# A change to a kernel

A Trainium2 kernel in raw Bass. Each change is traced through the code before it is run; then its result is given, and at the end why.

## The kernel

This version passes the check below. Parts that the changes do not touch are left out, as marked.

~~~python
from contextlib import ExitStack
import concourse.bass as bass
from concourse import mybir
F32, F32R, BF16, I32 = mybir.dt.float32, mybir.dt.float32r, mybir.dt.bfloat16, mybir.dt.int32
ALU = mybir.AluOpType
ACT = mybir.ActivationFunctionType
AX = mybir.AxisListType
P = 128
B, S, D = 4, 512, 512
NH, HD = 16, 32
NP = NH // 2
KT = D // P
TT = S // P
# ... lines 14 to 17 left out
EPS = 1e-5
NEG = -3.0e38
RSQRT_MAGIC = 1597463007.0
# ... lines 21 to 25 left out
class Chain:
    def __init__(self, eng, sem, base=0):
        self.eng, self.sem, self.base, self.n = eng, sem, base, 0
    def tick(self, ins):
        ins.then_inc(self.sem, 1)
        self.n += 1
        return self.n
    def need(self, n=None):
        self.eng.wait_ge(self.sem, self.base + (self.n if n is None else n))
SLOTS, LEAD = 4, 2
NB = 2 * B
def crossed(b):
    return b >= B
# ... lines 39 to 84 left out
def late(b):
    return b >= B - 1
def stored_at(b):
    return 7 if b == NB - 1 else 5 if late(b) and b != B else 4 if b == B else 3
# ... lines 89 to 118 left out
def decoder_layer(nc, xs_dram, xt_dram, ctx_dram, w_self, w_cross, rope_dram, w_nat, w_t, nf_steps, nf_limits,
# ... lines 120 to 162 left out
    with ctx:
        def sb(name, shape, dt):
            return ctx.enter_context(nc.sbuf_tensor(f"att_{name}", shape, dt))
        def sem(name):
            return ctx.enter_context(nc.semaphore(f"att_{name}"))
# ... lines 168 to 199 left out
        stats = sb("stats", [P, TT, 6], F32)
        mv = sb("mean_var", [P, TT, 2], F32)
        nwt = sb("newton", [P, 3, TT], F32)
        nwi = sb("newton_int", [P, TT], I32)
        ident = sb("ident", [P, P], F32)
        ones = sb("ones", [P, HD], F32)
        nsteps = sb("nf_steps", [P, 4 * 32], BF16)
        limits = sb("nf_limits", [P, 8], F32)
        zone = sb("nf_zone", [P, 2288], F32)
        def part(of, at, width, dt=F32):
            v = of[:, at // 4:at // 4 + width * (2 if dt == BF16 else 4) // 4]
            return v.bitcast(BF16) if dt == BF16 else v
        scaln, dqn = part(zone, 0, 264, BF16), part(zone, 528, 264, BF16)
        rec = dqf = part(zone, 1056, 264)
        sc, cen, qs, dq = (part(zone, 2112 + 768 * i, 384, BF16)[0:SB] for i in range(4))
        dq_t = part(zone, 2112, 384, BF16)[0:SB]
        rec_t = qr = part(zone, 5184, 384)[0:SB]
        scal, onesq = part(zone, 6720, 264, BF16), part(zone, 7248, P)
        tot, sumf, meanf = (part(zone, 7760 + 16 * i, 3) for i in range(3))
        mean, amax, qf = (part(zone, 7808 + 16 * i, 6, BF16) for i in range(3))
        ramax, rqf = (part(zone, 7856 + 32 * i, 6)[0:SB] for i in range(2))
        amax, qf = amax[0:SB], qf[0:SB]
        nat3 = [part(t, 0, 2816, BF16) for t in (vv[:, :, :].rearrange("p t c -> p (t c)"), zone)]
        xp = [part(t, 0, PIECE, BF16) for t in (cin, kz)]
        recb = part(kz, 1408, PIECE)
        homes = [(part(kz, 4224, CHUNK, BF16), part(kz, 7040, CW, BF16)),
                 (part(pt, 12288, CHUNK, BF16), part(pt, 15104, CW, BF16))]
        over = [part(zone, 2816 * k, CHUNK, BF16) for k in range(3)]
        wout = part(zone, 8448, CW, BF16)
        def home(u):
            return homes[0 if u < SELF_ROUNDS else 1]
        x0 = [xin[:, :, :], part(pt, 12288, 1024).rearrange("p (k c) -> p k c", k=2)]
        w0 = part(pt, 0, 3072).rearrange("p (k c) -> p k c", k=KT)
        wv0 = stage[:, :].rearrange("p (k c) -> p k c", k=KT)
        wo0 = kz[:, :].rearrange("p (k c) -> p k c", k=KT)
        qsw = part(pt, 12288, 1024).rearrange("p (a c) -> p a c", a=2)
        fx = [(xh, xl), (oh, ol)]
        fxin = pt[:, 2048:4096].rearrange("p (t d) -> p t d", t=TT)
        fraw, fy = (kz2[:, i, :, :] for i in range(2))
        sg, hh = (pt[:, 1024 * i:1024 * i + 1024].rearrange("p (a c) -> p a c", a=2) for i in range(2))
        hhi, hlo = qst[:, 0, :, :], qst[:, 1, :, :]
        E = FF * KT
        EARLY = [(0, 0), (0, 1), (1, 0), (1, 1), (1, 2), (1, 3), (0, 3), (0, 2)]
        two = lambda v: v.rearrange("p a c -> p (a c)")
        PIECES_F = [((wh, wl)[w][:, i, 0:1024], E * w + 1024 * i, 1024, E * (w + 1)) for w, i in EARLY]
        PIECES_F += [(two((kh, kl)[i // 2][:, 2 * (i % 2):2 * (i % 2) + 2, :]), 2 * E + 1024 * i, 1024, 2 * E + 1024 * (i + 1)) for i in range(KT)]
        for w in range(2):
            PIECES_F += [(two((qh, ql)[w][:, 0:2, :]), E * w + 4096, 1024, E * (w + 1)), ((qh, ql)[w][:, 2, :], E * w + 5120, 512, E * (w + 1))]
        PIECES_F += [(to, 2 * E + 512 * f, 512, 3 * E) for f, to in ((8, qh[:, 3, :]), (9, ql[:, 3, :]), (10, w3_last[:, :]))]
        staged = [part(t, 0, 1024, BF16) for t in (cin, rtab[:, 0, :], rtab[:, 1, :])]
        def ffn_weight(w, f, kt):
            at = (wh, wl)[w][:, f // 2, 512 * (f % 2):512 * (f % 2) + 512] if f < 8 else (qh, ql)[w][:, f - 8, :]
            return at[:, P * kt:P * kt + P]
        def ffn_rows(f):
            return (kh, kl)[f // 4][:, f % 4, :] if f < 8 else (qh[:, 3, :], ql[:, 3, :], w3_last[:, :])[f - 8]
        def ffn_piece(w, f):
            if f < 8:
                return (EARLY.index((w, f // 2)) if w < 2 else 2 * KT + f // 2) + 1
            return 3 * KT + (2 * w + (f - 8) // 2 if w < 2 else 4 + f - 8) + 1
        sco = ctx.enter_context(nc.psum_tensor("att_scores", [P, 2, 512], F32))
        stt = ctx.enter_context(nc.psum_tensor("att_scores_T", [P, 2, 1024], F32))
        pv = ctx.enter_context(nc.psum_tensor("att_pv", [P, 2, 512], F32))
        tab_in, const_ok, cst = sem("tab_in"), sem("const_ok"), sem("cst")
        mask_ok, kept = sem("mask_ok"), sem("probs_kept")
        wq_in, wkv_in, wo_in = sem("w_q_in"), sem("w_kv_in"), sem("w_out_in")
        w_hi, w_lo = sem("w_hi_ok"), sem("w_lo_ok")
        x_in, x_hi, x_lo = sem("x_in"), sem("x_hi_ok"), sem("x_lo_ok")
        c_in, c_split = sem("c_in"), sem("c_split")
        swapped, cosine, sine, summed = sem("swapped"), sem("raw_cos"), sem("swapped_sin"), sem("rope_sum")
        hi_ok, lo_ok, cut = sem("raw_hi_ok"), sem("raw_lo_ok"), sem("cross_raw_cut")
        cross_hi = sem("cross_raw_hi")
        stk = [sem(f"stack_in{s}") for s in range(SLOTS)]
        mro = [sem(f"mrow_in{s}") for s in range(SLOTS)]
        sc_full, sc_free = sem("sc_full"), sem("sc_free")
        st_full, st_free = sem("st_full"), sem("st_free")
        out_free = sem("out_free")
# ... lines 276 to 281 stand in the diff
        wv0_in, wv0_hi, wv0_lo, wo0_in, wo0_hi, wo0_lo = (sem(n) for n in (
            "wv0_in", "wv0_hi_ok", "wv0_lo_ok", "wo0_in", "wo0_hi_ok", "wo0_lo_ok"))
        first_in, first_read, first_hi, first_lo = (sem(n) for n in ("first_in", "first_read", "first_hi", "first_lo"))
        q1_swapped, q1_cos, q1_sin, q1_sum, max_free = (sem(n) for n in ("q1_swapped", "q1_cos", "q1_sin", "q1_sum", "max_free"))
        nat_in = [sem(f"nat_in{i}") for i in range(4)]
        scal_ok, tot_ok, rec_ok, scaln_ok, flat_out, sc_in = (sem(n) for n in (
            "scal_ok", "tot_ok", "rec_ok", "scaln_ok", "flat_out", "sc_in"))
        dq_ok, flatq_out, dqn_in, dqf_ok, rec_out, dq_out, nfc_in = (sem(n) for n in (
            "dq_ok", "flatq_out", "dqn_in", "dqf_ok", "rec_out", "dq_out", "nfc_in"))
        piece_in, piece_x = sem("piece_in"), sem("piece_x")
        piece_out = [sem(f"piece_out{i}") for i in range(2)]
        rows4_in, dqb_in, over_act, over_vec = (sem(n) for n in ("rows4_in", "dqb_in", "over_act", "over_vec"))
        dqr_out = [sem(f"dqr_out{i}") for i in range(2)]
        fa_full, fa_free, fb_full, fb_free = (sem(f"ffn_{n}") for n in ("a_full", "a_free", "b_full", "b_free"))
        fw_in, fw_ok = [sem(f"ffn_w_in{i}") for i in range(3)], sem("ffn_w_ok")
        fx_in, fx_hi, fx_lo, fres_in = (sem(f"ffn_{n}") for n in ("x_in", "x_hi", "x_lo", "res_in"))
        h_cut, fy_done, fy_free, f_ln, f_out = (sem(f"ffn_{n}") for n in ("h_cut", "y_done", "y_free", "ln_ok", "out"))
        fy_last = sem("ffn_y_last")
        round_ok, w_out, k1_ok = sem("round_ok"), sem("w_out"), sem("k1_ones")
        block = ctx.enter_context(nc.Block())
        TURN, FTILES = 4, B * FT
        fa, fb = sco, pv
        fpy = stt[:, :, :].rearrange("p a (b c) -> p (a b) c", b=2)
        def fa_use(n, f):
            return n * (FT + 3) + (f if f <= TURN or n == B - 1 else f + 3)
        def fb_use(n, f):
            return n * (FT + 1) + (f if f <= TURN or n == B - 1 else f + 1)
        def fa_turn(n, j):
            return n * (FT + 3) + TURN + 1 + j
        def fb_turn(n):
            return n * (FT + 1) + TURN + 1
        def kept_of(b, p, u):
            return 4 * (pairs(b, p) - pairs(B, 0)) + u + 1
        def wait_freed(eng, unit):
            by = {"out": out_free, "round": round_ok, "max": max_free, "first": first_in}
            eng.wait_ge(by[unit[0]] if unit[0] in by else st_free, FREED[unit])
        def wait_full(eng, unit):
            eng.wait_ge(st_full, AT[unit] + 1)
            return stt[:, AT[unit] % 2, :]
        def probs_of(b, r):
            width = 1536 if crossed(b) else 2048
            return pt[:, width * r:width * r + width]
        def wq_at(b, kt, g):
            return kt, 256 + P * g
        def wk_at(b, kt, g):
            return (g, 0) if crossed(b) else (kt, P * g)
        @block.sync
        def _(sp):
            def load_stacks(b, p):
                s, last = p % SLOTS, ("raw", b, "k0" if p < 4 else "q1")
                before = after(b, p, -SLOTS) if pairs(b, p) >= SLOTS else None
                if before:
                    sp.wait_ge(st_full, AT["exp", *before, 3] + 1)
                for lo in range(2):
                    if b == 0:
                        sp.wait_ge(first_lo if lo else first_hi, 2 if p < 2 else 3 if p < 4 else 5)
                        if p == SLOTS - 1:
                            sp.wait_ge(wv0_lo, 1)
                    elif lo:
                        if crossed(b):
                            sp.wait_ge(cut, CUT.index(last) + 1)
                        else:
                            sp.wait_ge(lo_ok, TURNED.index(last) + 1)
                    elif crossed(b):
                        sp.wait_ge(cross_hi, CUT.index(last) + 1)
                    else:
                        sp.wait_ge(hi_ok, TURNED.index(last) + 1)
                    at = 64 * (p % 2)
                    for row, src in ((64, ql),) if lo else ((0, qh), (32, qh)):
                        sp.dma_start(qst[row:row + HD, s, :, :].bitcast(F32),
                                     src[at:at + 64, p // 2, :].bitcast(F32)).then_inc(stk[s], 16)
# ... lines 353 to 416 left out
            def store(b, part=0, parts=1):
                ts = slice(TT // parts * part, TT // parts * (part + 1))
                sp.wait_ge(ln_ok, b + part + 1)
                sp.dma_start(outs_dram[b // B][b % B].rearrange("(t p) d -> p t d", p=P)[:, ts, :],
                             y[:, ts, :]).then_inc(y_out, 16)
# ... lines 422 to 543 left out
        def _(pool):
# ... lines 545 to 564 left out
            def lo_of_half(j):
                hi, lo, g = ((kh, kl, 0), (qh, ql, 0), (qh, ql, 1), (kh, kl, 1))[j]
                pool.wait_ge(first_hi, j + 1)
                pool.tensor_tensor(lo[:, g, :], rsum[:, j % 2, :], hi[:, g, :].bitcast(F32), ALU.subtract).then_inc(first_lo, 1)
            def lo_of_x(b, h):
                pool.wait_ge(x_hi, x_half(b, h))
                v = slice(2 * h, 2 * h + 2)
                pool.tensor_tensor(xl[:, v, :], xin[:, :, :], xh[:, v, :].bitcast(F32), ALU.subtract).then_inc(x_lo, 1)
# ... lines 573 to 583 left out
            def divide(i):
                pool.wait_ge(piece_in, 48 * (i + 1))
                pool.tensor_tensor(xp[i % 2], xp[i % 2], recb, ALU.mult).then_inc(piece_x, 1)
# ... lines 587 to 589 left out
            def split_turned(unit):
                b, what = unit[1:]
                hi, lo = (qh, ql) if what[0] == "q" else (kh, kl)
                g0 = 2 * int(what[1])
                for p in range(SLOTS):
                    pool.wait_ge(stk[p], STK[b - 1, p + (0 if what == "q0" else 4)])
                pool.wait_ge(summed, TURNED.index(unit) + 1)
                pool.tensor_copy(hi[:, g0:g0 + 2, :], rsum).then_inc(hi_ok, 1)
                pool.wait_ge(hi_ok, TURNED.index(unit) + 1)
                pool.tensor_tensor(lo[:, g0:g0 + 2, :], rsum, hi[:, g0:g0 + 2, :].bitcast(F32),
                                   ALU.subtract).then_inc(lo_ok, 1)
            def rotate(unit):
                u = TURNED.index(unit)
                pool.wait_ge(tab_in, 16)
                if u > 0:
                    pool.wait_ge(lo_ok, u)
                wait_freed(pool, unit)
                cos, sin = (rtab[:, i:i + 1, :].broadcast_to([P, 2, S]) for i in range(2))
                pool.tensor_tensor(rsum, raw[:, :].rearrange("p (a c) -> p a c", a=2), cos, ALU.mult).then_inc(cosine, 1)
                pool.wait_ge(swapped, u + 1)
                pool.wait_ge(cosine, u + 1)
                pool.tensor_tensor(rsw, rsw, sin, ALU.mult).then_inc(sine, 1)
                pool.wait_ge(sine, u + 1)
                pool.tensor_tensor(rsum, rsum, rsw, ALU.add).then_inc(summed, 1)
            def weighed(G):
                pool.wait_ge(o_over, G + 1)
                if G <= 1:
                    pool.wait_ge(scal_ok, 2 + G)
                elif G % KT == 0:
                    pool.wait_ge(st_full, AT["out", G // KT - 1, 1] + 1)
                if G > 0:
                    pool.wait_ge(o_ok, G)
                pool.tensor_tensor(pvr[:, 0, :], pvr[:, 0, :], turn[:, :], ALU.mult).then_inc(o_div, 1)
                pool.wait_ge(o_div, G + 1)
                pool.tensor_copy(oh[:, G % KT, :], pvr[:, 0, :]).then_inc(o_hi, 1)
                pool.wait_ge(o_hi, G + 1)
                pool.tensor_tensor(ol[:, G % KT, :], pvr[:, 0, :], oh[:, G % KT, :].bitcast(F32), ALU.subtract).then_inc(o_ok, 1)
            def lo_of_weights(i, out, whole, hi):
                pool.wait_ge(w_hi, i + 1)
                pool.tensor_tensor(out, whole, hi.bitcast(F32), ALU.subtract).then_inc(w_lo, 1)
            pool.wait_ge(x0_lo, 1)
            load_x(1, 0)
            for j in range(3):
                lo_of_half(j)
            cos, sin = (rtab[:, i:i + 1, :].broadcast_to([P, 2, S]) for i in range(2))
            pool.wait_ge(q1_swapped, 1)
            pool.wait_ge(first_lo, 3)
            pool.tensor_tensor(pvr[:, :, :], pvr[:, :, :], cos, ALU.mult).then_inc(q1_cos, 1)
            pool.tensor_tensor(qsw, qsw, sin, ALU.mult).then_inc(q1_sin, 1)
            pool.wait_ge(q1_cos, 1)
            pool.wait_ge(q1_sin, 1)
            pool.tensor_tensor(pvr[:, :, :], pvr[:, :, :], qsw, ALU.add).then_inc(q1_sum, 1)
            lo_of_half(3)
            pool.wait_ge(first_hi, 5)
            pool.tensor_tensor(ql[:, 2:4, :], pvr[:, :, :], qh[:, 2:4, :].bitcast(F32), ALU.subtract).then_inc(first_lo, 1)
            pool.wait_ge(first_lo, 5)
            def keep_causal(b, p, u):
                h, r = u // 2, u % 2
                at, every = 1536 * r + 1024 * h, (512, 384)[h]
                v = pt[:, at:at + 2 * every].rearrange("p (a c) -> p a c", a=2)[:, :, 0:P]
                wait_freed(pool, ("exp", b, p, u))
                if kept_of(b, p, u) > 1:
                    pool.wait_ge(kept, kept_of(b, p, u) - 1)
                pool.affine_select(out=v, in_=v, compare_op=ALU.is_ge, fill=0.0, base=0,
                                   pattern=[[0, 2], [1, P]], channel_multiplier=-1).then_inc(kept, 1)
            def ffn_convert(k):
                to, at, width, upto = PIECES_F[k]
                pool.wait_ge(fw_in[k % 3], 16 * (k // 3 + 1))
                if k > 0:
                    pool.wait_ge(fw_ok, k)
                if k == 2 * KT - 1:
                    pool.wait_ge(sc_free, unit_of(NB, 0, 0))
                if k == 2 * KT:
                    for p in range(SLOTS):
# ... lines 664 to 669 stand in the diff
                        keep_causal(b, p, 0)
                        keep_causal(b, p, 1)
                        if p in (3, 5):
                            weighed(pairs(b, p) // 2 - 1)
                        if b == B and p in (6, 7):
                            k = slice(2 * (p - 6), 2 * (p - 6) + 2)
# ... lines 676 to 681 stand in the diff
                        for h, src in enumerate((rsw, rsum)):
                            lo_of_weights(h, wl[:, 2 * h:2 * h + 2, 256:768], src, wh[:, 2 * h:2 * h + 2, 256:768])
                    if halved(b, p):
                        n, h = halved(b, p)
                        lo_of_x(n, h)
                        pool.wait_ge(x_lo, x_half(n, h))
                        load_x(n + h, 1 - h)
                    if (b, p) == (0, 0):
                        for h in range(2):
                            k = slice(2 * h, 2 * h + 2)
                            pool.wait_ge(wo0_hi, h + 1)
                            pool.tensor_tensor(wl[:, k, 1024:1536], wo0[:, k, :], wh[:, k, 1024:1536].bitcast(F32), ALU.subtract).then_inc(wo0_lo, 1)
                    if crossed(b + 1) and p in (1, 2):
                        nxt = (b + 1, 1) if p == 1 else (b + 2, 0)
                        pool.wait_ge(st_full, AT["raw", b + 1, f"x{p - 1}"] + 1)
                        if nxt[0] <= NB:
                            load_x(*nxt)
                    if crossed(b + 1) and b + 2 < NB and p == 4:
                        pool.wait_ge(c_split, b + 1 - B + 1)
                        load_context(b + 2)
                    if (b, p) == (B - 1, 5):
                        pool.wait_ge(o_ok, KT * b + 2)
                        pool.wait_ge(st_full, AT["round", SELF_ROUNDS - 1] + 1)
                        pool.wait_ge(round_ok, SELF_ROUNDS)
                        for done in piece_out:
                            pool.wait_ge(done, 8 * PIECES)
                        pool.memset(kst[96:97, 1, :, :].bitcast(F32), -1.0).then_inc(k1_ok, 1)
                        pool.wait_ge(k1_ok, 1)
                    if (b, p) == (B - 1, 3):
                        pool.wait_ge(st_full, AT["raw", B - 1, "v0"] + 1)
                        pool.wait_ge(w_lo, 4)
                        pool.memset(cmask[:, :], 0.0).then_inc(cst, 1)
                        pool.wait_ge(cst, 2)
                        pool.affine_select(out=cmask[:, S - P:S], in_=cmask[:, S - P:S], compare_op=ALU.is_ge, fill=NEG,
                                           base=0, pattern=[[-1, P]], channel_multiplier=1).then_inc(mask_ok, 1)
                        pool.wait_ge(mask_ok, 1)
                    def turn_next():
                        if not crossed(b + 1):
                            for what in made(b + 1, p - 1):
                                if what[0] != "v":
                                    split_turned(("raw", b + 1, what))
                            for what in made(b + 1, p):
                                if what[0] != "v":
                                    rotate(("raw", b + 1, what))
                    if b == 0:
                        turn_next()
                    if (b, p) == (0, 5):
                        pool.wait_ge(wo0_lo, 2)
                        load_piece(0)
                    mine = pieces_of(b, p)
                    for i in mine[0:1]:
                        divide(i)
                        store_piece(i)
                        if i + 1 < PIECES:
                            load_piece(i + 1)
                    if b > 0:
                        turn_next()
                    for i in mine[1:2]:
                        divide(i)
                        store_piece(i)
                        load_piece(i + 1)
                    if (b, p) == (B - 1, 2):
                        lo_of_weights(2, wl[:, :, 0:P], rtab[:, 0, :].rearrange("p (g c) -> p g c", g=KT), wh[:, :, 0:P])
                        lo_of_weights(3, wl[:, 0:2, 768:1024], rtab[:, 1, :].rearrange("p (g c) -> p g c", g=2), wh[:, 0:2, 768:1024])
                        pool.wait_ge(piece_out[0], 8 * PIECES)
                        load_context(B)
                    for k in {3: (0,), 4: (1,), 5: (2, 3), 7: (4, 5)}.get(p, ()) if b == NB - 1 else ():
                        ffn_convert(k)
            weighed(KT * NB - 1)
            for k in range(6, len(PIECES_F)):
                ffn_convert(k)
        @block.tensor
        def _(pe):
# ... lines 755 to 1109 left out
        def _(act):
# ... lines 1111 to 1309 left out
        def _(dve):
            V = nc.vector
            ch = Chain(dve, seq)
            def split_context(b):
# ... lines 1314 to 1316 left out
                ch.tick(V.tensor_copy(chi[:, :], cin[:, :]))
                ch.need()
                V.tensor_tensor(clo[:, :], cin[:, :], chi[:, :].bitcast(F32), ALU.subtract).then_inc(c_split, 1)
            def cut_raw(b, what):
                unit = ("raw", b, what)
                dve.wait_ge(cross_hi, CUT.index(unit) + 1)
                if what[0] == "x":
                    h = int(what[1])
                    V.tensor_tensor(xl[:, :, 256 * h:256 * h + 256].rearrange("p k (i c) -> p i k c", i=2),
                                    raw[:, :].rearrange("p (i k c) -> p i k c", i=2, c=P),
                                    xh[:, :, 256 * h:256 * h + 256].bitcast(F32).rearrange("p k (i c) -> p i k c", i=2),
                                    ALU.subtract).then_inc(cut, 1)
# ... lines 1329 to 1331 left out
                V.tensor_tensor(lo[:, g0:g0 + 2, :], raw[:, :].rearrange("p (a c) -> p a c", a=2),
                                hi[:, g0:g0 + 2, :].bitcast(F32), ALU.subtract).then_inc(cut, 1)
# ... lines 1334 to 1347 left out
            def begin_half(j):
                r, sw, sm = (t[:, j % 2, :] for t in (raw[:, :].rearrange("p (a c) -> p a c", a=2), rsw, rsum))
                dve.wait_ge(first_in, j + 1)
                ch.tick(V.stream_shuffle(sw, r, [i ^ 2 for i in range(32)]))
# ... lines 1352 to 1354 left out
                V.tensor_tensor(sm, r, rtab[:, 0, :], ALU.mult).then_inc(first_read, 1)
            def end_half(j):
                hi, g = ((kh, 0), (qh, 0), (qh, 1), (kh, 1))[j]
                sw, sm = (t[:, j % 2, :] for t in (rsw, rsum))
                ch.need()
                ch.tick(V.tensor_tensor(sw, sw, rtab[:, 1, :], ALU.mult))
                ch.need()
                dve.wait_ge(first_read, j + 1)
                ch.tick(V.tensor_tensor(sm, sm, sw, ALU.add))
                ch.need()
# ... lines 1365 to 1369 left out
            def maxima(b, p, t):
                if crossed(b):
# ... lines 1372 to 1374 left out
                    for r in range(2):
                        dve.wait_ge(sc_full, unit_of(b, p, t) + r + 1)
                        V.tensor_tensor_reduce(out=sco[:, r, 0:width], in0=sco[:, r, 0:width], in1=cmask[:, S - width:S],
                                               scale=1.0, scalar=NEG, op0=ALU.add, op1=ALU.max,
# ... lines 1379 to 1383 left out
            def sums_of(G):
# ... lines 1385 to 1387 left out
                ch.tick(V.transpose(turn[:, :], pvr[:, 1, :]))
                ch.need()
                picked = turn[:, :].rearrange("p (b c) -> p b c", c=32)[:, :, 0]
                for h in range(2):
                    ch.tick(V.reciprocal(rcp[64 * h:64 * h + 64, :], picked[64 - 64 * h:128 - 64 * h, :]))
            def over_sums(G):
                ch.need()
# ... lines 1395 to 1398 left out
            def add_residual(b, k):
                dve.wait_ge(res_in, 16 * TT * (b + 1))
                bank = wait_full(dve, ("out", b, k))
                ch.tick(V.tensor_tensor(y[:, 2 * k, :], bank[:, 0:512], y[:, 2 * k, :], ALU.add))
                V.tensor_tensor(y[:, 2 * k + 1, :], bank[:, 512:1024], y[:, 2 * k + 1, :], ALU.add).then_inc(out_free, 1)
            def moments(b, k):
                ch.need()
                wait_freed(dve, ("out", b, k))
                for t in (2 * k, 2 * k + 1):
                    ch.tick(V.bn_stats(stats[:, t, :], y[:, t, :]))
            def begin_spread(ts, rounds=1):
                lo, hi = ts[0], ts[-1] + 1
                aggregate(V, ch, mv, stats, nwt, ts)
                first_root(V, ch, mv[:, lo:hi, 1], nwt[:, :, lo:hi], nwi[:, lo:hi])
                improve_root(V, ch, nwt[:, :, lo:hi], rounds)
            def end_spread(ts, rounds=2):
                lo, hi = ts[0], ts[-1] + 1
                improve_root(V, ch, nwt[:, :, lo:hi], rounds)
                ch.need()
            def spread(ts):
                begin_spread(ts)
                end_spread(ts)
            def scale_rows(ts, end):
                for t in ts:
                    last = V.tensor_scalar(y[:, t, :], y[:, t, :], mv[:, t, 0:1], nwt[:, 1, t:t + 1],
                                           ALU.subtract, ALU.mult)
                    if t < end:
                        ch.tick(last)
                    else:
                        last.then_inc(ln_ok, 1)
            def layer_norm(ts):
                spread(ts)
                scale_rows(ts, ts[-1])
# ... lines 1432 to 1456 left out
            def reciprocals():
                ch.tick(V.reciprocal(rec, scal))
                ch.need()
# ... lines 1460 to 1462 left out
            def mean_of_scalers():
                dve.wait_ge(st_free, FREED["sums",])
                ch.tick(V.tensor_scalar(mean[:, 0:NW], sumf, 1.0 / NB4, None, ALU.mult))
                ch.need()
                ch.tick(V.tensor_copy(meanf, mean[:, 0:NW]))
            def centre_scalers():
                ch.need()
                dve.wait_ge(sc_in, 16)
                ch.tick(V.tensor_tensor(cen.rearrange("p (w x) -> p w x", w=NW), sc.rearrange("p (w x) -> p w x", w=NW), of_w, ALU.subtract))
                ch.need()
                ch.tick(V.tensor_reduce(amax, six(cen), AX.X, ALU.max, apply_absolute_value=True))
            def scales_of_scalers():
                ch.need()
                ch.tick(V.reciprocal(ramax, amax))
                ch.need()
                ch.tick(V.tensor_scalar(qf, ramax, 128.0, None, ALU.mult))
                ch.need()
                ch.tick(V.reciprocal(rqf, qf))
            def quantise_scalers():
                ch.need()
                ch.tick(V.tensor_tensor(six(qs), six(cen), qf[:, :, None].broadcast_to([SB, 6, 64]), ALU.mult))
                ch.need()
                dve.wait_ge(rec_out, 16 * NW)
                ch.tick(V.tensor_scalar(qr, qs, MAGIC, -MAGIC, ALU.add, ALU.add))
                ch.need()
                ch.tick(V.tensor_scalar(qr, qr, 127.0, -128.0, ALU.min, ALU.max))
                ch.need()
                ch.tick(V.tensor_tensor(six(dq), six(qr), rqf[:, :, None].broadcast_to([SB, 6, 64]), ALU.mult))
                ch.need()
                V.tensor_tensor(dq.rearrange("p (w x) -> p w x", w=NW), dq.rearrange("p (w x) -> p w x", w=NW), of_w, ALU.add).then_inc(dq_ok, 1)
            def order_dequantised():
                dve.wait_ge(dqn_in, 16 * NW)
                for w in range(NW):
                    V.tensor_copy(order_of(dqf, w, False), order_of(dqn, w, True)).then_inc(dqf_ok, 1)
            def exceed(u, k):
                x4, dqb = home(u)
                mine = [j for j in range(4) if j not in scalar_passes(u)]
                if k == mine[0]:
                    dve.wait_ge(rows4_in, 16 * (u + 1))
                    if u == 0:
                        dve.wait_ge(nfc_in, 32)
                        dve.wait_ge(dq_out, 16 * NW)
                if k == 3:
                    dve.wait_ge(over_act, ACT_PASSES[u + 1])
                    dve.wait_ge(over_vec, VEC_PASSES[u + 1] - 1)
                V.tensor_scalar((over + [x4])[k], x4, limits[:, k:k + 1], 2.0, ALU.is_gt, ALU.mult).then_inc(over_vec, 1)
            def exceeds(u, ks):
                for k in ks:
                    if u is not None and k not in scalar_passes(u):
                        exceed(u, k)
            def scale_rounded(u):
                bank = wait_full(dve, ("round", u))
                x4, dqb = home(u)
                base = NF4[0] + sum(STEP[4 * k + h] / 2 for k in scalar_passes(u) for h in range(4))
                dve.wait_ge(dqb_in, 16 * (u + 1))
                if u > 0:
                    dve.wait_ge(w_out, 64 * u)
                V.scalar_tensor_tensor(wout, bank[:, 0:CW], base, dqb, ALU.add, ALU.mult).then_inc(round_ok, 1)
            def lo_of_first_x(h):
                dve.wait_ge(x0_hi, h + 1)
                V.tensor_tensor(xl[:, 2 * h:2 * h + 2, :], x0[h], xh[:, 2 * h:2 * h + 2, :].bitcast(F32), ALU.subtract).then_inc(x0_lo, 1)
            def lo_of_first_weights(kt):
                dve.wait_ge(w0_hi, kt + 1)
                V.tensor_tensor(wl[:, kt, 0:768], w0[:, kt, :], wh[:, kt, 0:768].bitcast(F32), ALU.subtract).then_inc(w0_lo, 1)
            for h in range(2):
                lo_of_first_x(h)
            for kt in range(KT):
                lo_of_first_weights(kt)
            largest(0)
            for j in range(2):
                rotate_half(j)
            dve.wait_ge(wv0_hi, 1)
            V.tensor_tensor(wl[:, :, 768:1024], wv0, wh[:, :, 768:1024].bitcast(F32), ALU.subtract).then_inc(wv0_lo, 1)
            rotate_half(2)
            wait_freed(dve, ("raw", 0, "q1"))
            V.stream_shuffle(qsw, pvr[:, :, :], [i ^ 2 for i in range(32)]).then_inc(q1_swapped, 1)
            for t in range(TT):
                first_maxima(t)
            for t in range(TT):
                maxima(0, 1, t)
            for b in range(NB):
                for p in range(NP):
                    fore = after(b, p, LEAD)
                    G = pairs(b, p) // 2 - 1
                    mid, end = rounds_of(b, p)
                    if p == 1 and b > 0:
                        maxima(*fore, 0)
                        maxima(*fore, 1)
                        exceeds(mid, range(4))
                        add_residual(b - 1, 0)
                        maxima(*fore, 2)
                        if mid is not None:
                            scale_rounded(mid)
                        moments(b - 1, 0)
                        exceeds(end, (1, 2, 3))
                        add_residual(b - 1, 1)
                        maxima(*fore, 3)
                        if end is not None:
                            scale_rounded(end)
# ... lines 1562 to 1567 stand in the diff
                    if fore:
                        maxima(*fore, 0)
                        largest_behind(b, p, 0)
                    if (b, p) == (0, 0):
                        begin_half(3)
                    if b == 0 and p > 0:
                        turn_first(p - 1)
                    if b > 0 and not late(b) and p == 2:
                        end_spread(range(TT))
                    if b == B - 1 and p == 3:
                        begin_spread(range(TT))
                    if (b, p) == (B - 1, 4):
                        scale_rows(range(0, 2), TT - 1)
                    if fore:
                        maxima(*fore, 1)
                        largest_behind(b, p, 1)
                    if (b, p) == (0, 0):
                        end_half(3)
                    if b > 0 and not late(b) and p == 2:
                        scale_rows(range(TT), TT - 1)
# ... lines 1588 to 1605 stand in the diff
                        rows_of_scalers()
                    if (b, p) == (0, 6):
                        scales_of_scalers()
                        quantise_scalers()
                    beside = 0 < b < B - 1 and p == 6
                    if not beside:
                        exceeds(end, (1, 2))
                    if fore and not quick:
                        maxima(*fore, 2)
                        largest_behind(b, p, 2)
                    if (b, p) == (0, 0):
                        dve.wait_ge(q1_sum, 1)
                        V.tensor_copy(qh[:, 2:4, :], pvr[:, :, :]).then_inc(first_hi, 1)
# ... lines 1619 to 1632 stand in the diff
                        for what in made(b + 1, p)[:-1]:
                            cut_raw(b + 1, what)
                    early = bool(made(b + 1, p)) or p == 1
                    if fore and early and not quick:
                        maxima(*fore, 3)
                        largest_behind(b, p, 3)
                    if end is not None:
                        scale_rounded(end)
                    if (b, p) == (0, 7):
                        order_dequantised()
                    if fore and not early:
                        maxima(*fore, 3)
                        largest_behind(b, p, 3)
                    if (b, p) == (0, 5):
                        mean_of_scalers()
                        centre_scalers()
                    for what in made(b + 1, p)[-1:]:
                        if crossed(b + 1):
                            cut_raw(b + 1, what)
                        elif what[0] != "v" and b > 0:
                            swap(("raw", b + 1, what))
                    if (b, p) == (B - 1, 3):
                        split_context(B)
            sums_of(KT * NB - 1)
            over_sums(KT * NB - 1)
            def ffn_tile(g):
                n, f = divmod(g, FT)
                ia, ib = fa_use(n, f), fb_use(n, f)
                dve.wait_ge(fa_free, ia + 1)
                dve.wait_ge(fb_full, ib + 1)
                V.tensor_tensor(hh[:, g % 2, :], sg[:, g % 2, :], fb[:, ib % 2, :], ALU.mult).then_inc(fb_free, 1)
                if g >= 2:
                    dve.wait_ge(fy_done, g - 1)
                dve.wait_ge(fb_free, ib + 1)
                ch.tick(V.tensor_copy(hhi[:, g % 2, :], hh[:, g % 2, :]))
                ch.need()
                V.tensor_tensor(hlo[:, g % 2, :], hh[:, g % 2, :], hhi[:, g % 2, :].bitcast(F32), ALU.subtract).then_inc(h_cut, 1)
            def ffn_turned(n):
                dve.wait_ge(fb_full, fb_turn(n) + 1)
                if n > 0:
                    dve.wait_ge(fx_lo, n)
                V.tensor_copy(fraw[:, 3, :], fb[:, fb_turn(n) % 2, :]).then_inc(fb_free, 1)
            def ffn_cut(n):
                hi, lo = fx[(n + 1) % 2]
                dve.wait_ge(fx_hi, n + 1)
                V.tensor_tensor(lo[:, :, :], fraw, hi[:, :, :].bitcast(F32), ALU.subtract).then_inc(fx_lo, 1)
            def ffn_residual(n):
                dve.wait_ge(fy_done, FT * (n + 1))
                dve.wait_ge(fres_in, 16 * (n + 1))
                for t in range(TT):
                    V.tensor_tensor(fy[:, t, :], fpy[:, t, :], fy[:, t, :], ALU.add).then_inc(fy_free, 1)
            def ffn_moments(n):
                for t in range(TT):
                    dve.wait_ge(fy_free, TT * n + t + 1)
                    ch.tick(V.bn_stats(stats[:, t, :], fy[:, t, :]))
            def ffn_norm(n):
                aggregate(V, ch, mv, stats, nwt, range(TT))
                first_root(V, ch, mv[:, :, 1], nwt, nwi)
                improve_root(V, ch, nwt, 3)
                ch.need()
                for t in range(TT):
                    last = V.tensor_scalar(fy[:, t, :], fy[:, t, :], mv[:, t, 0:1], nwt[:, 1, t:t + 1],
                                           ALU.subtract, ALU.mult)
                    if t < TT - 1:
                        ch.tick(last)
                    else:
                        last.then_inc(f_ln, 1)
            for g in range(FTILES):
                n, f = divmod(g, FT)
                ffn_tile(g)
                if g == 1:
# ... lines 1704 to 1720 left out
            for t in range(TT):
                dve.wait_ge(fy_last, t + 1)
                ch.tick(V.tensor_tensor(fy[:, t, :], fpy[:, t, :], fy[:, t, :], ALU.add))
                ch.need()
                ch.tick(V.bn_stats(stats[:, t, :], fy[:, t, :]))
            aggregate(V, ch, mv, stats, nwt, range(TT))
            first_root(V, ch, mv[:, :, 1], nwt, nwi)
            improve_root(V, ch, nwt, 3)
            ch.need()
            for t in range(TT):
                V.tensor_scalar(fy[:, t, :], fy[:, t, :], mv[:, t, 0:1], nwt[:, 1, t:t + 1],
                                ALU.subtract, ALU.mult).then_inc(f_ln, 1)
def aggregate(V, ch, mv, stats, t, tiles):
    ch.need()
    ch.tick(V.memset(t[:, 2, tiles[0]:tiles[-1] + 1], 0.0))
    for i in tiles:
        ch.tick(V.bn_aggr(mv[:, i, :], stats[:, i, :]))
    ch.need()
def first_root(V, ch, var, t, ti):
    v, z = t[:, 0, :], t[:, 1, :]
    ch.tick(V.tensor_scalar(v, var, EPS, None, ALU.add))
    ch.need()
    ch.tick(V.tensor_single_scalar(ti[:, :], v.bitcast(I32), 1, ALU.arith_shift_right))
    ch.need()
    ch.tick(V.tensor_scalar(z.bitcast(I32), ti[:, :], -1.0, RSQRT_MAGIC, ALU.mult, ALU.add))
def improve_root(V, ch, t, rounds):
    v, z, h = t[:, 0, :], t[:, 1, :], t[:, 2, :]
    for _ in range(rounds):
        ch.need()
        ch.tick(V.scalar_tensor_tensor(h, z, -0.5, z, ALU.mult, ALU.mult))
        ch.need()
        ch.tick(V.tensor_tensor(h, h, v, ALU.mult))
        ch.need()
        ch.tick(V.scalar_tensor_tensor(z, h, 1.5, z, ALU.add, ALU.mult))
# ... lines 1755 to 1819 left out
~~~

## The check

Each version is built for the chip and then run in the instruction-level simulator with its race detector on. The run must end, and the outputs must be finite and agree with the reference within bounds. A version can fail by a data race, a semaphore race, a deadlock, NaN or inf, wrong values, a read of memory that it has not written, or a refusal by the build. The simulator fills memory that was never written with NaN and refuses most reads of bytes that still belong to an earlier tile. The race detector takes semaphore waits and drains, with what follows from them, as order. Queue order serves between TensorE's matmuls and transposes, except in the row-tile case below; on another engine it does not order a compute instruction's write after an earlier compute instruction's read, whatever the distance. It also counts as data races, when nothing orders them, two engines on one PSUM bank and 32-partition quadrant, reads included; two matmuls from different row tiles of one tiling mode into one bank and quadrant; and two Pool instructions in which different Q7 cores both read or both write the same 16 partitions, the cores being counted from each operand's start partition. A wait on an engine's compute instruction covers its earlier compute instructions. Most reads of SBUF or PSUM bytes last written under another tensor's name are refused, padding included.

## Change 1, to the kernel above

~~~diff
--- before.py
+++ after.py
@@ -276,6 +276,7 @@
         pv_half, pv_done, pv_free = sem("pv_half"), sem("pv_done"), sem("pv_free")
         o_over, o_div, o_hi, o_ok, res_in = sem("o_over_sums"), sem("o_divided"), sem("o_hi_ok"), sem("o_ok"), sem("res_in")
         ln_ok, y_out, seq = sem("ln_ok"), sem("y_out"), sem("seq")
+        var_ok, pool_seq = sem("variances_ok"), sem("pool_seq")
         x0_in, x0_hi, x0_lo = [sem("x0_in0"), sem("x0_in1")], sem("x0_hi_ok"), sem("x0_lo_ok")
         w0_in = [sem(f"w0_in{kt}") for kt in range(KT)]
         w0_hi, w0_lo, v0_full, v0_free = (sem(n) for n in ("w0_hi_ok", "w0_lo_ok", "first_v_full", "first_v_free"))
@@ -664,6 +665,31 @@
                         pool.wait_ge(stk[p], STK[NB - 1, p + SLOTS])
                     pool.wait_ge(cut, len(CUT))
                 pool.tensor_copy(to, staged[k % 3][:, 0:width]).then_inc(fw_ok, 1)
+            roots = Chain(pool, pool_seq)
+            def root(b):
+                v, z, h = nwt[:, 0, :], nwt[:, 1, :], nwt[:, 2, :]
+                pool.wait_ge(var_ok, b - B + 1)
+                roots.tick(pool.tensor_single_scalar(nwi[:, :], v.bitcast(I32), 1, ALU.arith_shift_right))
+                roots.need()
+                roots.tick(pool.tensor_scalar(z.bitcast(I32), nwi[:, :], -1.0, RSQRT_MAGIC, ALU.mult, ALU.add))
+                for _ in range(3):
+                    roots.need()
+                    roots.tick(pool.tensor_tensor(h, z, z, ALU.mult))
+                    roots.need()
+                    roots.tick(pool.tensor_tensor(h, h, v, ALU.mult))
+                    roots.need()
+                    roots.tick(pool.tensor_scalar(h, h, -0.5, 1.5, ALU.mult, ALU.add))
+                    roots.need()
+                    roots.tick(pool.tensor_tensor(z, z, h, ALU.mult))
+                roots.need()
+            def scale_rows(ts):
+                for t in ts:
+                    last = pool.tensor_scalar(y[:, t, :], y[:, t, :], mv[:, t, 0:1], nwt[:, 1, t:t + 1], ALU.subtract, ALU.mult)
+                    if t < TT - 1:
+                        roots.tick(last)
+                    else:
+                        roots.need()
+                        last.then_inc(ln_ok, 1)
             for b in range(NB):
                 for p in range(NP):
                     if crossed(b):
@@ -676,6 +702,11 @@
                             lo_of_weights(p - 2, wl[:, k, 1024:1536], y[:, k, :], wh[:, k, 1024:1536])
                         keep_causal(b, p, 2)
                         keep_causal(b, p, 3)
+                        if p == 2:
+                            root(b)
+                            scale_rows(range(0, 2))
+                        if p == 3:
+                            scale_rows(range(2, TT))
                     if p % 2 == 0 and pairs(b, p) > 2 and not (crossed(b) and p > 0) or (b, p) == (0, 3) or crossed(b) and p == 7:
                         weighed(pairs(b, p) // 2 - 1)
                     if (b, p) == (B - 1, 1):
@@ -1562,6 +1593,11 @@
                         moments(b - 1, 1)
                         if not late(b):
                             begin_spread(range(TT))
+                        if crossed(b):
+                            if b > B:
+                                dve.wait_ge(ln_ok, b - 1)
+                            aggregate(V, ch, mv, stats, nwt, range(TT))
+                            V.tensor_scalar(nwt[:, 0, :], mv[:, :, 1], EPS, None, ALU.add).then_inc(var_ok, 1)
                         for what in made(b + 1, p):
                             cut_raw(b + 1, what)
                         continue
@@ -1588,18 +1624,10 @@
                     quick = crossed(b) and bool(made(b + 1, p))
                     if quick:
                         maxima(*fore, 2)
-                    if crossed(b) and b < NB - 1 and p == 3:
-                        begin_spread(range(TT))
-                    if late(b) and b < NB - 1 and p == 3:
+                    if b == B - 1 and p == 3:
                         end_spread(range(TT))
-                    if b == B and p == 3:
-                        scale_rows(range(TT), TT - 1)
                     if b == B - 1 and p == 4:
                         scale_rows(range(2, TT), TT - 1)
-                    if (b, p) == (NB - 1, 7):
-                        scale_rows(range(TT), TT - 1)
-                    if quick and b > B and p == 5:
-                        scale_rows(range(0, 2), TT - 1)
                     if p % 2 == 0 and pairs(b, p) > 0:
                         sums_of(G)
                     if (b, p) == (0, 4):
@@ -1619,14 +1647,10 @@
                     if quick:
                         maxima(*fore, 3)
                     exceeds(end, (1, 2, 3) if beside else (3,))
-                    if quick and b > B and p == 5:
-                        scale_rows(range(2, TT), TT - 1)
                     if crossed(b) and b + 1 < NB and p == 3:
                         split_context(b + 1)
                     if p % 2 == 0 and pairs(b, p) > 0:
                         over_sums(G)
-                    if (b, p) == (NB - 1, 6):
-                        spread(range(TT))
                     if (b, p) == (0, 4):
                         reciprocals()
                     if crossed(b + 1):
~~~

### Trace

1. Hunks in order.
 - 276: new semaphores `var_ok` and `pool_seq`.
 - 664: Pool gains `roots`, `root(b)` and its own `scale_rows`, over `nwt` [P,3,4], `nwi` [P,4], `mv`, `y` and `ln_ok`.
 - 676: Pool calls `root(b)` and rows 0-1 at crossed p=2, and rows 2-3 at p=3.
 - 1562: DVE at (b,1), crossed, waits on `ln_ok` if b>B, aggregates, writes `nwt[:, 0, :]` and increments `var_ok`.
 - 1588: the DVE spreads and scalings for crossed b are removed. `end_spread` stays for b=3, p=3.
 - 1619: the p=5 scaling and the p=6 `spread` are removed.

2. Coverage of batches. Iteration b normalises batch b-1. For b=1,2, `begin_spread` at p=1 is kept, with `end_spread` and `scale_rows` at p=2. For b=3, the kept lines are `if b == B - 1 and p == 3: begin_spread(range(TT))`, the rewritten `end_spread` at p=3, and rows 0-1 and 2-3 at p=4. For b=4..7, every removed DVE call has a Pool counterpart. No batch is done twice or missed. Batch 7's normalisation lies in lines left out.

3. Values of `ln_ok`. DVE gives 1, 2, 3 at b=1, 2, 3. Pool adds one at t=3 of b=4..7, giving 4, 5, 6, 7. `dve.wait_ge(ln_ok, b - 1)` asks for 4 at b=5 (given by Pool at (4,3)), 5 at b=6 and 6 at b=7. `store` of batch b asks for b+1, which is the same count. The numbers agree.

4. Can `ln_ok`, now incremented by two engines, be met by the wrong increment? Pool's fourth follows `pool.wait_ge(var_ok, 1)`. That is raised by a DVE instruction after the third increment, and a wait covers earlier DVE work. Pool's fifth needs `var_ok` 2, which DVE raises only after waiting for `ln_ok` 4. An eighth from DVE would need batch 7's out bank, which follows `weighed(KT * NB - 1)`, itself after Pool's last scaling. The increments form one sequence.

5. `var_ok`: Pool waits for 1, 2, 3, 4 at b=4..7 through `b - B + 1`. DVE raises one per crossed b. The next increment comes after `ln_ok` from the Pool work that followed the previous wait, so no increment can overtake a wait.

6. First crossed trip, b=4. `moments(3,1)` ticks `bn_stats`, then `aggregate` opens with `ch.need()`. It clears `nwt[:, 2, 0:4]`, writes `mv` and ends with `ch.need()`. The `tensor_scalar` into `nwt[:, 0, :]` therefore sees settled `mv`. Does `aggregate` overwrite `mv` or `nwt` while batch 2's last `scale_rows` at (3,4) still reads them? That t=3 instruction is not ticked, but many later ticked DVE instructions are waited for by the opening `ch.need()`, and a wait covers earlier work. The hazard is covered.

7. Trip b=5. Pool read `mv` and read or wrote all three `nwt` rows at (4,2) and (4,3). DVE's `wait_ge(ln_ok, 4)` precedes the memset. The instruction raising it is Pool's t=3 scaling, after rows 0-2. `stats` is touched only by DVE and stays on its chain.

8. `root`. The shift reads `v`, written by DVE before `var_ok`. It ticks to 1, then `need`, then z is written (2). Each of three rounds has four ticks, every one preceded by `roots.need()`, reaching 14, with a final `need`. No Pool instruction reads another's unsettled output, and rewriting h follows a wait on the reader of the old h. The row ticks give 15, 16, 17, so the wait in the last `need` is 17 at b=4. The next root adds on from there without reset. All operands start at partition 0 with 128 partitions, so each Q7 core keeps its own 16.

9. The form `roots.need(); last.then_inc(ln_ok, 1)` puts the wait behind the t=3 instruction in the queue, while the increment is attached to that instruction. Is `ln_ok` then early for rows 0-2? The check lets a wait on an engine's instruction cover its earlier ones, so row 3's completion covers them. The wait itself needs 17 ticks already issued, so it cannot stall for ever.

10. Arithmetic. Pool computes h = z·z, h·v, then -0.5·h+1.5, and z·h, which is the old `(h + 1.5) * z` Newton step. Three rounds match the old 1+2. `EPS` is added on DVE. The integer seed may round to fp32, a relative disturbance near 2^-24 of the pattern that Newton absorbs.

11. `y`. Pool scales in place after `var_ok`, which follows `add_residual(b-1, 1)` and the `bn_stats` reads. The store waits on `ln_ok`, and the next residual addition waits on `res_in`; the load lines are left out. At b=4, p=6 and 7, Pool reads `y` as weights behind `w_hi`; the DMA filling them is left out too, but the norm now finishes no later in program order than before (p=3).

12. Deadlock? Pool at (b,2) waits for DVE (b,1), which needs `maxima` of (b,3) and the out units of b-1. Those need `weighed` of the last group of b-1, called at Pool p=0 by `p % 2 == 0 and ... not (crossed(b) and p > 0)`, before `root`. Scores of (b,3) come before their own exponentials, so `keep_causal(b,3,*)` is not needed for them. `keep_causal(b,2,*)` is issued before the root. DVE's wait for `ln_ok` concerns Pool (b-1,3), whose own wait was on DVE (b-1,1). No loop appears in the printed lines; PE's order is left out.

13. Removed waits. The dropped DVE calls carried `ch.need()` only. `sums_of` and `over_sums` own a `ch.need()`, and `weighed` waits on `o_over`. At each of p=3, 5, 6, 7 some crossed batch already ran without a spread there (b=7 at p=3 and 5, b=4 at p=6 and 7). The FFN's `aggregate` and `first_root` reuse `mv`, `nwt` and `nwi` after PE's work that depends on Pool's last `weighed`, covering Pool's last reads.

14. Legality on Pool. All operands are in SBUF, so the bar on PSUM is respected. Pointer scalars `mv[:, t, 0:1]` and `nwt[:, 1, t:t + 1]` are both fp32. The new kind of operation is `ALU.arith_shift_right` on int32. The Trainium skill's GPSIMD page describes ordinary elementwise work as fp32 and exact 32-bit integer add; it does not say whether this engine accepts an int32 shift. That stays an open risk of a refusal, with no printed line proving it.

15. Weighing. Counts, hazards and waits close. The riskiest new access is DVE's rewriting of `mv` and `nwt` under Pool's reads, closed by `dve.wait_ge(ln_ok, b - 1)`. The remaining doubt is the build's acceptance of the int32 shift on Pool. The forecast is that the version should pass, with a refusal the likeliest alternative.

Verdict before the run: it passes the check (chance of passing: 60 in 100).

### Result

The version was refused by the build.

~~~text
AssertionError: tensor_scalar on nc.gpsimd: op0=arith_shift_right and op1=bypass must each be one of bypass, add, subtract, mult, max, min, is_equal, is_gt, is_ge, is_le, is_lt, the Pool engine's TENSOR_SCALAR op set (neuron-cc: NCC_IXCG966 "Instruction engine check failed (Pool)"; a bit-vector op pair is a Vector-engine-only form there, NCC_IBIR766). not_equal and the bit-vector ops run on nc.vector.tensor_scalar; divide, pow, mod and abs_max on neither engine's tensor_scalar
  line 1783, in build: decoder_layer(nc, (x, x1, x2), xt, ctx_t, w_self, w_cross, rope, w_nat, w_t, nf_steps, nf_limits, wq, (x1, x2), out)
  line 544, in decoder_layer: @block.gpsimd
  line 706, in _: root(b)
  line 672, in root: roots.tick(pool.tensor_single_scalar(nwi[:, :], v.bitcast(I32), 1, ALU.arith_shift_right))
~~~

## Trying a fix

Step 14 left this refusal open. Line 672 in `root` gives Pool `arith_shift_right`, outside the allowed TENSOR_SCALAR set. DVE must write `nwi` before raising `var_ok`. Pool can keep the `mult`/`add` seed, the Newton steps and the row scaling.

~~~diff
--- before.py
+++ after.py
@@ -670,6 +670,4 @@
                 v, z, h = nwt[:, 0, :], nwt[:, 1, :], nwt[:, 2, :]
                 pool.wait_ge(var_ok, b - B + 1)
-                roots.tick(pool.tensor_single_scalar(nwi[:, :], v.bitcast(I32), 1, ALU.arith_shift_right))
-                roots.need()
                 roots.tick(pool.tensor_scalar(z.bitcast(I32), nwi[:, :], -1.0, RSQRT_MAGIC, ALU.mult, ALU.add))
                 for _ in range(3):
@@ -1598,5 +1596,7 @@
                                 dve.wait_ge(ln_ok, b - 1)
                             aggregate(V, ch, mv, stats, nwt, range(TT))
-                            V.tensor_scalar(nwt[:, 0, :], mv[:, :, 1], EPS, None, ALU.add).then_inc(var_ok, 1)
+                            ch.tick(V.tensor_scalar(nwt[:, 0, :], mv[:, :, 1], EPS, None, ALU.add))
+                            ch.need()
+                            V.tensor_single_scalar(nwi[:, :], nwt[:, 0, :].bitcast(I32), 1, ALU.arith_shift_right).then_inc(var_ok, 1)
                         for what in made(b + 1, p):
                             cut_raw(b + 1, what)
~~~

The shift now runs on DVE, as in `first_root`, after a wait for the `EPS` addition. `var_ok` covers both `nwt[:, 0, :]` and `nwi`, and from b=5 the `ln_ok` wait protects Pool's old reads of `nwi`. Each root now makes 13 ticks, which `Chain` counts itself. A refusal of Pool's int32 `mult`/`add`, or an ordering fault behind left-out lines, remains possible but less likely than passing. Chance of passing: 80 in 100.

The patched version passed the check.

The run confirms that Pool accepts the seed's int32 `mult`/`add` and that order and values hold in the check; the patched version was not run on a chip. It cures the fault. "DVE must write `nwi`" is too strong: the message bars the shift on Pool, not Pool's writing of `nwi`. Given up is the shift's move to Pool, with one more `ch.need()` on DVE. The printed code shows no other such shift on Pool.

## Why change 1 failed

The message gives the deciding rule: both ops of a Pool `tensor_scalar` have to be in that engine's set, and bit-vector ops belong on the Vector engine. In the kernel before the change the same shift stood in `first_root`, whose printed calls all pass `V = nc.vector`; that choice of engine protected it. The change kept the opcode and changed the engine.

On a chip. The build refuses this version, so no program exists and nothing reaches a chip.

The trace in hindsight. Step 14 reached the right line and failed to decide it. It singled out `ALU.arith_shift_right` on int32 as new to Pool, and step 15 then forecast a pass with refusal as "the likeliest alternative". That treated an unknown op as probably accepted.

The printed code gave that forecast no support. The printed Pool arithmetic of the earlier kernel is `tensor_tensor` with `mult`, `add` or `subtract`, plus copies, memsets and `affine_select`; no `tensor_scalar` appears there. So the move introduced an instruction form as well as an op that Pool had not been seen to take; step 14 named only the op as new. The message states the exact op set.

The counts of steps 3, 5 and 8 hold for the failing version's code. In the patched version `root` ticks 1 + 3·4 = 13 times, and the three row ticks bring the count to 16 at b=4. The refusal left the failing version's order and values unrun; the patched version, which keeps Pool's seed line, Newton rounds and row scaling, passed.

To carry over. When work moves from the Vector engine to Pool, check each op of a `tensor_scalar` against the Pool set in the message. A shift is outside it, so the `tensor_scalar` shift in the seed of a bit-trick reciprocal root has to stay on the Vector engine, while the multiply and add steps of the seed and the refinement can run on Pool, as they do in the patched version.
